# A change to a kernel

A Trainium2 kernel in raw Bass. Each change is traced through the code before it is run; then its result is given, and at the end why.

## The inputs

From the reference program:

~~~python
kernel_name = 'mk_hybrid_d1_jaxref_r8_52f1ac'
~~~

The reference program's inputs, by name, type and shape:

~~~text
L0_attn_a_x: float32 [1, 2048, 256]
L0_attn_a_Wq: float32 [256, 256]
L0_attn_a_bq: float32 [256]
L0_attn_a_Wk: float32 [64, 256]
L0_attn_a_bk: float32 [64]
L0_attn_a_Wv: float32 [64, 256]
L0_attn_a_bv: float32 [64]
L0_attn_a_Wo: float32 [256, 256]
L0_attn_a_bo: float32 [256]
L0_attn_b_Wq: float32 [256, 256]
L0_attn_b_Wk: float32 [256, 256]
L0_attn_b_Wv: float32 [256, 256]
L0_attn_b_Wo: float32 [256, 256]
L0_ffn_gate_W_packed: int32 [2048, 128]
L0_ffn_gate_scales: float32 [2048, 8]
L0_ffn_up_W_packed: int32 [2048, 128]
L0_ffn_up_scales: float32 [2048, 8]
L0_ffn_down_W_packed: int32 [256, 1024]
L0_ffn_down_scales: float32 [256, 64]
~~~

## The kernel

This version passes the check below. Parts that the changes do not touch are left out, as marked.

~~~python
from contextlib import ExitStack
import numpy as np
import concourse.bass as bass
from concourse import mybir
F32 = mybir.dt.float32
F32R = mybir.dt.float32r
I32 = mybir.dt.int32
BF16 = mybir.dt.bfloat16
ALU = mybir.AluOpType
ACT = mybir.ActivationFunctionType
AX = mybir.AxisListType
P = 128
S = 2048
D = 256
NB = S // P
KC = D // P
TW = 512
NT = S // TW
BT = TW // P
HD = 16
NHEAD = 16
GH = 4
NG = NHEAD // GH
QROWS = 3 * HD
MROW = 2 * QROWS
F = 2048
NF = F // P
BLK = 32
EPS = 1e-5
SCALE = HD ** -0.5
NEG_BIG = -3.0e38
VC = 32
WCH = 6 * P
class Tools:
    phases = 0
    whole = None
    def __init__(self, nc, ctx):
        self.nc, self.ctx = nc, ctx
        Tools.phases += 1
        self.at = Tools.phases
    def sb(self, name, shape, dt=F32):
        return self.ctx.enter_context(self.nc.sbuf_tensor(f"{name}_{self.at}", shape, dt))
    def ps(self, name, shape, dt=F32):
        return self.ctx.enter_context(self.nc.psum_tensor(f"{name}_{self.at}", shape, dt))
    def sem(self, name):
        return Tools.whole.enter_context(self.nc.semaphore(f"{name}_{self.at}"))
# ... lines 47 to 49 left out
def split3(pe, out, lhs, rhs, start, stop):
    (lh, ll), (rh, rl) = lhs, rhs
    pe.matmul(out, ll, rh, start=start, stop=False)
    pe.matmul(out, lh, rl, start=False, stop=False)
    return pe.matmul(out, lh, rh, start=False, stop=stop)
def setup_phase(nc, io, per):
    with ExitStack() as ctx:
        t = Tools(nc, ctx)
        nat = t.sb("w_natural", [P, 13, D])
        ps = [t.ps(f"wt_ps{i}", [P, KC, P]) for i in range(4)]
        s_w, s_x, s_id, s_t, s_h, s_l, s_m = (t.sem(n) for n in
                                              ("s_w", "s_x", "s_id", "s_t", "s_h", "s_l", "s_m"))
        chunks = per["chunks"]
        block = ctx.enter_context(nc.Block())
# ... lines 64 to 90 left out
        def _(pool):
            ident, mask = per["ident"], per["mask"]
# ... lines 93 to 101 left out
            last = mask[:, TW - P:TW]
# ... lines 103 to 113 left out
        def _(pe):
            pe.wait_ge(s_id, 1)
            pe.wait_ge(s_w, 16 * n_w)
            for c in range(len(chunks)):
                if c >= 4:
                    pe.wait_ge(s_l, c - 3)
                for k in range(KC):
                    last = pe.transpose(ps[c % 4][:, k, :], nat[:, c, k * P:(k + 1) * P], per["ident"][:, :])
# ... lines 122 to 145 left out
class Dequant:
    def __init__(self, t, io, per):
        self.io, self.per = io, per
        NI = 3 * P
        self.pk = [t.sb(f"packed{i}", [P, NI], I32) for i in range(2)]
        self.mg = t.sb("magnitude", [P, NI, 2], I32)
        self.sg = t.sb("signbit", [P, NI, 2], I32)
        self.r1 = t.sb("over4", [P, NI * 2])
        self.r2 = t.sb("over6", [P, NI * 2])
        self.mf = t.sb("magnitude_f", [P, NI * 2])
        self.sf = t.sb("sign_f", [P, NI * 2])
        self.wv = t.sb("w_values", [P, 2 * NI])
        self.wt = t.sb("w_turned", [P, 2 * NI])
        self.st = [t.sb(f"w_parts{i}", [P, 2, WCH], F32R) for i in range(2)]
        self.s_ld = [t.sem(f"s_dq_ld{i}") for i in range(2)]
        self.s_st = [t.sem(f"s_dq_st{i}") for i in range(2)]
        self.s_x, self.s_y, self.s_c, self.s_wv, self.s_hl = (t.sem(n) for n in ("s_dq_x", "s_dq_y", "s_dq_c", "s_dq_wv", "s_dq_hl"))
    def load(self, sp, i, j):
        n, b, io = i * NDQ + j, j % 2, self.io
        hold(sp, self.per, self.s_x, i * NDQ + max(j - 1, 0))
        for m, w in enumerate(("gate", "up")):
            sp.dma_start(self.pk[b][:, m * P:(m + 1) * P],
                         io[w].rearrange("(n p) k -> n p k", p=P)[bass.ds(n, 1), :, :].rearrange("o p k -> p (o k)")).then_inc(self.s_ld[b], 16)
        sp.dma_start(self.pk[b][:, 2 * P:3 * P].rearrange("p (h k) -> p h k", h=2),
                     io["down"].rearrange("(h p) k -> p h k", p=P)[:, :, bass.ds(n * 64, 64)]).then_inc(self.s_ld[b], 16)
# ... lines 171 to 183 left out
    def transpose(self, pe, i, j, out):
        hold(pe, self.per, self.s_wv, i * NDQ + (j + 1))
        for c in range(6):
            last = pe.transpose(out[:, c // 4, (c % 4) * P:(c % 4 + 1) * P], self.wv[:, c * P:(c + 1) * P], self.per["ident"][:, :])
        return last
# ... lines 189 to 191 left out
    def values(self, pool, i, s_e, count):
        flat = lambda x: x[:, :, :].rearrange("p n k -> p (n k)")
        r1, r2, mf, sf = self.r1[:, :], self.r2[:, :], self.mf[:, :], self.sf[:, :]
        CH = 6
        for j in range(NDQ):
            n, b = i * NDQ + j, j % 2
            done = [0]
            def step(op):
                op.then_inc(self.s_c, 1)
# ... lines 201 to 203 left out
            pool.tensor_copy(mf, flat(self.mg)).then_inc(self.s_c, 1)
            done[0] += 1
            step(pool.tensor_scalar(sf, flat(self.sg), -1.0, 0.5, ALU.mult, ALU.add))
            hold(pool, self.per, self.s_y, n + 1)
            step(pool.tensor_tensor(r1, r1, r2, ALU.add))
            step(pool.tensor_tensor(mf, mf, r1, ALU.add))
            step(pool.tensor_tensor(mf, mf, sf, ALU.mult))
            sc = self.per["scales"][:, bass.ds(n, 1), :].rearrange("p o s -> p (o s)")
            pool.tensor_tensor(self.wv[:, :].rearrange("p (s n) -> p s n", n=BLK),
                               self.mf[:, :].rearrange("p (s n) -> p s n", n=BLK),
                               sc.unsqueeze(2).to_broadcast([P, 24, BLK]), ALU.mult).then_inc(self.s_wv, 1)
            hold(pool, self.per, s_e, count(j))
            hold(pool, self.per, self.s_st[b], i * (16 * NDQ // 2) + 16 * (j // 2))
            pool.tensor_copy(self.st[b][:, 0, :], self.wt[:, :]).then_inc(self.s_c, 1)
            hold(pool, self.per, self.s_c, (n + 1) * CH)
            pool.tensor_tensor(self.st[b][:, 1, :], self.wt[:, :], self.st[b][:, 0, :].bitcast(F32),
                               ALU.subtract).then_inc(self.s_hl, 1)
            hold(pool, self.per, self.s_hl, n + 1)
            pool.dma_start(self.per["w_scr"][bass.ds(n, 1), :, :].rearrange("o p n -> p (o n)"),
                           self.st[b][:, :, :].bitcast(F32).rearrange("p a n -> p (a n)")).then_inc(self.s_st[b], 16)
    def stored(self, pool):
# ... lines 225 to 319 stand in the diff
        if rope:
# ... lines 321 to 346 stand in the diff
                a, r = ps[2 * (n % 2)], ps[2 * (n % 2) + 1]
                for out, rotated in ((a, False), (r, True)) if rope else ((a, False),):
                    for k in range(KC):
                        o = rot if rotated else at
# ... lines 351 to 382 stand in the diff
                                             in1=per["cos"][0:rows, cols], op0=ALU.add, op1=ALU.mult).then_inc(s_c, 1)
# ... lines 384 to 414 stand in the diff
                else:
# ... lines 416 to 449 stand in the diff
GROUP_M = [("M", t, qb, h, c) for t in range(NT) for qb in range(BT) for h in range(GH) for c in range(t + 1)]
def attention_plan(extra):
    def tagged(u, nxt, items):
        out = []
        for x in items:
            out.append(("M", u) + x[1:] + (nxt,))
            if x[2:] == (BT - 1, GH - 1, x[1]):
                out.append(("R", u, x[1], nxt))
        return out
    before = tagged(0, 1, GROUP_M[:LEAD])
    maxima = tagged(0, 0, GROUP_M[LEAD:]) + tagged(1, 0, GROUP_M) + tagged(0, 1, GROUP_M[:LEAD])
    steps = [(u, t, kb) for u in range(2) for t in range(NT) for kb in range(BT * (t + 1))]
    def m_cost(t, qb, c):
        return COL0 + (TW if c < t else (qb + 1) * P)
    m_all = sum(m_cost(t, qb, c) for _, t, qb, h, c in GROUP_M)
    m_lead = sum(m_cost(t, qb, c) for _, t, qb, h, c in GROUP_M[:LEAD])
    cost = [0]
    for t in range(NT):
        for kb in range(BT * (t + 1)):
            cost.append(cost[-1] + COL0 + TW - P * max(0, kb - BT * t))
    plan, late, held, at, done = [], [], [], 0, 0
    for n, (u, t, kb) in enumerate(steps):
        s = n % (len(steps) // 2) + 1
        if s <= KNEE:
            upto = u * m_all + (m_all - m_lead) * cost[s] / cost[KNEE]
        else:
            upto = u * m_all + (m_all - m_lead) + m_lead * (cost[s] - cost[KNEE]) / (cost[-1] - cost[KNEE])
# ... lines 477 to 479 left out
        held, part = [], []
# ... lines 481 to 493 left out
        late.append([("PV", u, t, kb)] + ([("O", u, t)] if kb == BT * (t + 1) - 1 else []))
    for x in late:
        plan += x
    out, wait = [], []
    for x in plan:
        if x[0] == "O":
            wait.append([x, 0])
            continue
        out.append(x)
        if x[0] == "PV" and wait:
            wait[0][1] += 1
            if wait[0][1] == 1:
                out.append(wait.pop(0)[0])
    out += held + [x for x, _ in wait]
    return before, out
class Heads:
    def __init__(self, t_, per, layer):
        self.per, self.layer = per, layer
        self.shared = layer == "a"
        self.NKP = 1 if self.shared else 2
        self.qt = [t_.sb(f"qt{u}", [P, 2, S], F32R) for u in range(2)]
# ... lines 515 to 549 stand in the diff
def attention_phase(nc, io, per, layer, heads):
    shared, NKP, qt, kt, vg = heads.shared, heads.NKP, heads.qt, heads.kt, heads.vg
    extra = layer == "a"
    with ExitStack() as ctx:
        t_ = Tools(nc, ctx)
        NPR = 3
        pr = [t_.sb(f"probs{i}", [P, GH, TW]) for i in range(NPR)]
        junk = [t_.sb(f"masked{i}", [P, TW]) for i in range(3)]
        mp = [t_.sb(f"chunk_max{i}", [P, BT, GH, NT]) for i in range(2)]
        neg = [t_.sb(f"neg_max{i}", [P, BT, GH]) for i in range(2)]
        ot = t_.sb("o_t", [P, TW])
        rc = t_.sb("recip", [P, BT * GH])
        dq = Dequant(t_, io, per) if extra else None
        ps_s = [t_.ps(f"ps_s{p}", [P, 2, TW]) for p in range(2)]
        ring = [t_.ps(f"ring{i}", [P, TW]) for i in range(3)]
        ps_o = t_.ps("ps_o", [P, TW])
        s_qk = [t_.sem(f"s_qk{u}") for u in range(2)]
        s_vg = [t_.sem(f"s_vg{u}") for u in range(2)]
        s_rf, s_rd, s_neg, s_s, s_e, s_pv, s_ot, s_rc = (t_.sem(n) for n in (
            "s_ring_full", "s_ring_done", "s_neg", "s_scores", "s_exp", "s_pv", "s_ot", "s_recip"))
        before, plan = attention_plan(extra)
# ... lines 571 to 584 left out
        def last_row(x):
            rows = [y for y in scored if y[0] == "R"]
            j = rows.index(x)
            return scored[rows[j - 2]] + 1 if j >= 2 else 0
        block = ctx.enter_context(nc.Block())
# ... lines 590 to 592 left out
        def _(sp):
            with sp.Fori(0, TURNS) as i:
                for u, g in ((1, i * 2 + 1), (0, (TURNS - 1 - i) * 2)):
# ... lines 596 to 599 left out
                    done = scored[first]
# ... lines 601 to 610 left out
        def _(pe):
            def scores_for_max(x, n):
# ... lines 613 to 615 left out
                pe.matmul(ring[n % 3][:, 0:w], qt[u][0:MROW, h // 2, q0:q0 + P],
                          kt[u][(h // 2) % NKP][h % 2][0:MROW, c * TW:c * TW + w], start=True, stop=True).then_inc(s_rf, 1)
            def rows(x):
                _, u, t, _ = x
                for p in range(2):
                    for b in range(BT):
                        last = pe.transpose(ps_s[0][0:2, p, b * P:(b + 1) * P], neg[t % 2][:, b, 2 * p:2 * p + 2],
# ... lines 623 to 634 left out
            with pe.Fori(0, TURNS) as i:
                n_rows = 0
                for x in plan:
# ... lines 638 to 653 left out
                    elif x[0] == "S":
# ... lines 655 to 660 left out
                        for h in range(2):
                            last = pe.matmul(ps_s[p][:, h, 0:TW - w0], kt[u][p % NKP][h][:, kb * P:(kb + 1) * P],
                                             qt[u][:, p, t * TW + w0:(t + 1) * TW],
                                             start=True, stop=kb < BT * t)
                        if kb >= BT * t:
                            for h in range(2):
                                last = pe.matmul(ps_s[p][:, h, 0:P], per["ident_bf"][:, :], per["mask_t"][:, :],
                                                 start=False, stop=True)
                        last.then_inc(s_s, 1)
                    elif x[0] == "PV":
# ... lines 671 to 678 left out
                        for h in range(GH):
                            v = vg[u][:, kb, 0:VC] if shared else vg[u][:, kb, h * VC:(h + 1) * VC]
                            last = pe.matmul(ps_o[32 * h:32 * h + VC, w0:TW], v, pr[n][:, h, w0:TW],
                                             start=kb == 0, stop=kb == BT * (t + 1) - 1)
                        last.then_inc(s_pv, 1)
                    elif x[0] == "O":
                        _, u, t = x
                        pe.wait_ge(s_ot, i * NTL + (u * NT + t + 1))
                        for b in range(BT):
                            last = pe.transpose(ring[n % 3][:, b * P:(b + 1) * P], ot[:, b * P:(b + 1) * P], per["ident"][:, :])
                        last.then_inc(s_rf, 1)
        @block.scalar
        def _(act):
            def rows(x):
# ... lines 693 to 728 left out
        def _(dve):
            def chunk_max(x, n):
                _, u, t, qb, h, c, _ = x
                dst = mp[t % 2][:, qb, h, c:c + 1]
# ... lines 733 to 748 left out
            with dve.Fori(0, TURNS) as i:
                for x in [x for x in plan if x[0] in "MOX"]:
# ... lines 751 to 764 left out
                    else:
# ... lines 766 to 768 left out
                        dve.reciprocal(rc[:, :].rearrange("p (q h) -> p q h", q=BT), o[:, :, :, HD]).then_inc(s_rc, 1)
                        dve.wait_ge(s_rc, i * NTL + (k + 1))
                        dst = per["att"][:, t * BT:(t + 1) * BT, bass.ds((i * 2 + u) * (GH * HD), GH * HD)]
                        dve.tensor_tensor(dst.rearrange("p b (h d) -> p b h d", h=GH), o[:, :, :, 0:HD],
                                          rc[:, :].rearrange("p (q h) -> p q h", q=BT).unsqueeze(3).to_broadcast([P, BT, GH, HD]),
                                          ALU.mult).then_inc(s_rd, 1)
def output_phase(nc, io, per, layer):
    wo = 3 * P if layer == "a" else 6 * P
    with ExitStack() as ctx:
        t = Tools(nc, ctx)
        ps = [t.ps(f"at_ps{i}", [P, KC, P]) for i in range(2)]
        po = [t.ps(f"o_ps{i}", [P, D]) for i in range(2)]
        at = [t.sb(f"att_t{i}", [P, 2, KC, P], F32R) for i in range(2)]
        s_t, s_h, s_l, s_o, s_x, s_b = (t.sem(n) for n in ("s_t", "s_h", "s_l", "s_o", "s_x", "s_b"))
        att, x, wt = per["att"], per["x"], per["wt_" + layer]
        block = ctx.enter_context(nc.Block())
        @block.tensor
        def _(pe):
            def turn(b):
                if b >= 2:
                    pe.wait_ge(s_l, b - 1)
                for k in range(KC):
                    last = pe.transpose(ps[b % 2][:, k, :], att[:, b, k * P:(k + 1) * P], per["ident"][:, :])
                last.then_inc(s_t, 1)
            turn(0)
            for b in range(NB):
                if b + 1 < NB:
                    turn(b + 1)
                pe.wait_ge(s_l, b + 1)
                if b >= 2:
                    pe.wait_ge(s_x, b - 1)
                for k in range(KC):
                    a = at[b % 2]
                    last = split3(pe, po[b % 2][:, :], (a[:, 0, k, :], a[:, 1, k, :]),
                                  (wt[:, 0, k, wo:wo + D], wt[:, 1, k, wo:wo + D]), k == 0, k == KC - 1)
                last.then_inc(s_o, 1)
        @block.scalar
        def _(act):
            for b in range(NB):
                act.wait_ge(s_t, b + 1)
                if b >= 2:
                    act.wait_ge(s_o, b - 1)
                act.activation(at[b % 2][:, 0, :, :], ps[b % 2][:, :, :], ACT.Copy).then_inc(s_h, 1)
        def add(dve, b):
            dve.wait_ge(s_o, b + 1)
            if layer == "a":
                dve.wait_ge(s_b, b + 1)
            dve.tensor_tensor(x[:, b, :], x[:, b, :], po[b % 2][:, :], ALU.add).then_inc(s_x, 1)
        @block.vector
        def _(dve):
            for b in range(NB):
                dve.wait_ge(s_h, b + 1)
                dve.tensor_tensor(at[b % 2][:, 1, :, :], ps[b % 2][:, :, :], at[b % 2][:, 0, :, :].bitcast(F32),
                                  ALU.subtract).then_inc(s_l, 1)
                if b:
                    add(dve, b - 1)
            add(dve, NB - 1)
        @block.gpsimd
        def _(pool):
            for b in range(NB if layer == "a" else 0):
                pool.tensor_tensor(x[:, b, :], x[:, b, :], per["bo"][:, :], ALU.add).then_inc(s_b, 1)
def mlp_phase(nc, io, per, store):
    LAG = 2
    with ExitStack() as ctx:
        t = Tools(nc, ctx)
# ... lines 834 to 841 stand in the diff
        NI = 3
        ih = [t.sb(f"inter_hi{i}", [P, TW], F32R) for i in range(NI)]
        il = [t.sb(f"inter_lo{i}", [P, TW], F32R) for i in range(NI)]
        s_w = per["s_w"]
        s_gu, s_sq, s_arg, s_th, s_gl, s_i, s_ih, s_il, s_d, s_dx, s_out = (t.sem(n) for n in (
            "s_gu", "s_sq", "s_arg", "s_tanh", "s_gelu", "s_inter", "s_ih", "s_il", "s_down", "s_dx", "s_out"))
        block = ctx.enter_context(nc.Block())
        C = 0.7978845608028654
        B = 0.044715
        @block.sync
        def _(sp):
            for n in range(NF):
                sp.dma_start(w[:, n, :, :].bitcast(F32).rearrange("p a n -> p (a n)"), per["w_scr"][n, :, :]).then_inc(s_w[n], 16)
            if store:
                ov = io["out"].rearrange("o (b p) d -> p (o b) d", p=P)
                with sp.Fori(0, NT) as i:
                    hold(sp, per, s_dx, i + 1)
                    sp.dma_start(ov[:, bass.ds(i * BT, BT), :], per["x"][:, bass.ds(i * BT, BT), :]).then_inc(s_out, 16)
# ... lines 860 to 879 stand in the diff
                        for k in range(KC):
                            o = (2 * m + k) * P
                            last = split3(pe, out[:, :], (w[:, n, 0, o:o + P], w[:, n, 1, o:o + P]),
                                          ln.parts(k, cols), k == 0, k == KC - 1)
                    last.then_inc(s_gu, 1)
                    if n >= LAG:
# ... lines 886 to 895 stand in the diff
                    act.activation(ta[n % 2][:, :], ps_g[n % 2][:, :], ACT.Square, scale=B ** 0.5).then_inc(s_sq, 1)
                def third(n):
                    act.wait_ge(s_i, i * NF + n + 1)
                    act.wait_ge(s_d, i * NF + max(n - NI + 1, 0))
                    act.activation(ih[n % NI][:, :], ti[n % 2][:, :], ACT.Copy).then_inc(s_ih, 1)
                for n in range(NF):
                    first(n)
                    act.wait_ge(s_arg, i * NF + n + 1)
                    act.wait_ge(s_gl, i * NF + max(n - 1, 0))
# ... lines 905 to 917 stand in the diff
                    dve.wait_ge(s_th, i * NF + n + 1)
                    dve.scalar_tensor_tensor(out=tb[b][:, :], in0=tb[b][:, :], scalar=1.0, in1=ps_g[b][:, :],
                                             op0=ALU.add, op1=ALU.mult).then_inc(s_gl, 1)
                    dve.wait_ge(s_gl, i * NF + n + 1)
# ... lines 922 to 930 stand in the diff
                for n in range(NF):
                    pool.wait_ge(s_ih, i * NF + n + 1)
                    pool.tensor_tensor(il[n % NI][:, :], ti[n % 2][:, :], ih[n % NI][:, :].bitcast(F32),
                                       ALU.subtract).then_inc(s_il, 1)
def attend(nc, io, per, layer, heads):
    with ExitStack() as ctx:
        per["att"] = Tools(nc, ctx).sb("attended", [P, NB, D])
        attention_phase(nc, io, per, layer, heads)
        output_phase(nc, io, per, layer)
def build(nc, io):
    Tools.phases = 0
    with ExitStack() as ctx:
        Tools.whole = ctx
        t = Tools(nc, ctx)
        per = {
            "x": t.sb("x", [P, NB, D]),
            "wt_b": t.sb("w_t_b", [P, 2, KC, 8 * P], F32R),
            "ident": t.sb("ident", [P, P]),
            "mask": t.sb("mask", [P, TW]),
            "ident_bf": t.sb("ident_bf", [P, P], BF16),
            "mask_t": t.sb("mask_t", [P, P], BF16),
            "q_scr": nc.dram_tensor("q_scr", (NHEAD, QROWS, S), F32, kind="Internal").ap(),
            "k_scr": nc.dram_tensor("k_scr", (NHEAD, QROWS, S), F32, kind="Internal").ap(),
            "v_scr_a": nc.dram_tensor("v_scr_a", (NB, P, NG * VC), F32, kind="Internal").ap(),
            "v_scr_b": nc.dram_tensor("v_scr_b", (NB, P, NHEAD * VC), F32, kind="Internal").ap(),
            "w_scr": nc.dram_tensor("w_scr", (NF, P, 2 * WCH), F32, kind="Internal").ap(),
            "held": t.sem("s_held"), "s_w": [t.sem(f"s_w{n}") for n in range(NF)], "nkv_a": NG, "nkv_b": NHEAD,
# ... lines 958 to 963 left out
        with ExitStack() as first:
# ... lines 965 to 967 left out
            heads = Heads(e, per, "a")
# ... lines 969 to 976 left out
        with ExitStack() as second:
            heads = Heads(Tools(nc, second), per, "b")
# ... lines 979 to 993 left out
def kernel(**inputs):
# ... lines 995 to 998 left out
    for key, a in [(k, inputs[n]) for k, n in _NAMES.items()] + list(shape_constants().items()):
        a = np.ascontiguousarray(a)
        arrays[f"in_{key}"] = a
        io[key] = nc.dram_tensor(f"in_{key}", a.shape, mybir.dt.from_np(a.dtype), kind="ExternalInput").ap()
    io["out"] = nc.dram_tensor("out", (1, S, D), F32, kind="ExternalOutput").ap()
# ... lines 1004 to 1006 left out
~~~

## The check

Each version is built for the chip and then run in the instruction-level simulator with its race detector on. The run must end, and the outputs must be finite and agree with the reference within bounds. A version can fail by a data race, a semaphore race, a deadlock, NaN or inf, wrong values, a read of memory that it has not written, or a refusal by the build. The simulator fills memory that was never written with NaN and refuses most reads of bytes that still belong to an earlier tile. The race detector takes semaphore waits and drains, with what follows from them, as order. Queue order serves between TensorE's matmuls and transposes, except in the row-tile case below; on another engine it does not order a compute instruction's write after an earlier compute instruction's read, whatever the distance. It also counts as data races, when nothing orders them, two engines on one PSUM bank and 32-partition quadrant, reads included; two matmuls from different row tiles of one tiling mode into one bank and quadrant; and two Pool instructions in which different Q7 cores both read or both write the same 16 partitions, the cores being counted from each operand's start partition. A wait on an engine's compute instruction covers its earlier compute instructions. Most reads of SBUF or PSUM bytes last written under another tensor's name are refused, padding included.

## Change 1, to the kernel above

~~~diff
--- before.py
+++ after.py
@@ -225,95 +225,82 @@
         for b in range(2):
             pool.wait_ge(self.s_st[b], 16 * (NF // 2))
 class NormT:
-    def __init__(self, nc, t, per, ps):
-        self.nc, self.per, self.ps = nc, per, ps
+    def __init__(self, nc, t, per, slots):
+        self.nc, self.per, self.slots = nc, per, slots
         self.xnt = t.sb("xnt", [P, 2, KC, S], F32R)
-        self.xn = [t.sb(f"xn{i}", [P, BT, D]) for i in range(2)]
+        self.xn = t.sb("xn", [P, BT, D])
         self.st = t.sb("ln_stats", [P, NB, 6])
         self.mv = t.sb("ln_meanvar", [P, NB, 2])
-        self.sm = t.sb("ln_small", [P, 4, NB])
-        self.s_c, self.s_sq, self.s_xn, self.s_t, self.s_h, self.s_l = (
-            t.sem(n) for n in ("ln_c", "ln_sq", "ln_xn", "ln_t", "ln_h", "ln_l"))
-    def vector(self, dve):
-        x, st, mv, sm = self.per["x"], self.st, self.mv, self.sm
-        for b in range(NB):
+        self.sm = t.sb("ln_small", [P, 3, NB])
+        self.s_c, self.s_xn, self.s_t, self.s_h, self.s_l = (t.sem(n) for n in ("ln_c", "ln_xn", "ln_t", "ln_h", "ln_l"))
+    def stats(self, dve, tile):
+        x, st, mv = self.per["x"], self.st, self.mv
+        blocks = range(tile * BT, (tile + 1) * BT)
+        done = tile * 14
+        def chained(op, k):
+            op.then_inc(self.s_c, 1)
+            dve.wait_ge(self.s_c, done + k)
+        for b in blocks:
             op = dve.bn_stats(st[:, b, :], x[:, b, :])
-        op.then_inc(self.s_c, 1)
-        dve.wait_ge(self.s_c, 1)
-        for b in range(NB):
+        chained(op, 1)
+        for b in blocks:
             op = dve.bn_aggr(mv[:, b, :], st[:, b, :])
-        op.then_inc(self.s_c, 1)
-        dve.wait_ge(self.s_c, 2)
-        ve, sd, r, rstd = (sm[:, j, :] for j in range(4))
-        dve.tensor_scalar(ve, mv[:, :, 1], EPS, None, ALU.add).then_inc(self.s_c, 1)
-        dve.wait_ge(self.s_sq, 1)
-        dve.reciprocal(r, sd).then_inc(self.s_c, 1)
-        dve.wait_ge(self.s_c, 4)
-        dve.tensor_tensor(r, ve, r, ALU.mult).then_inc(self.s_c, 1)
-        dve.wait_ge(self.s_c, 5)
-        dve.scalar_tensor_tensor(out=sd, in0=r, scalar=1.0, in1=sd, op0=ALU.mult, op1=ALU.add).then_inc(self.s_c, 1)
-        dve.wait_ge(self.s_c, 6)
-        dve.tensor_scalar(sd, sd, 0.5, None, ALU.mult).then_inc(self.s_c, 1)
-        dve.wait_ge(self.s_c, 7)
-        dve.reciprocal(rstd, sd).then_inc(self.s_c, 1)
-        dve.wait_ge(self.s_c, 8)
-        def norm(tile, par):
-            for b in range(BT):
-                blk = tile * BT + b
-                dve.tensor_scalar(self.xn[par][:, b, :], x[:, blk, :], mv[:, blk, 0:1], sm[:, 3, blk:blk + 1],
-                                  ALU.subtract, ALU.mult).then_inc(self.s_xn, 1)
-        norm(0, 0)
-        norm(1, 1)
-        for tile in range(NT):
-            for k in range(KC):
-                n = tile * KC + k
-                dve.wait_ge(self.s_h, n + 1)
-                sl = (slice(None), slice(None))
-                dve.tensor_tensor(self.xnt[:, 1, k, tile * TW:(tile + 1) * TW], self.ps[n % 4][:, :],
-                                  self.xnt[:, 0, k, tile * TW:(tile + 1) * TW].bitcast(F32),
-                                  ALU.subtract).then_inc(self.s_l, 1)
-            if tile + 2 < NT:
-                norm(tile + 2, tile % 2)
-    def scalar(self, act):
-        act.wait_ge(self.s_c, 3)
-        act.activation(self.sm[:, 1, :], self.sm[:, 0, :], ACT.Sqrt).then_inc(self.s_sq, 1)
-        for tile in range(NT):
-            for k in range(KC):
-                n = tile * KC + k
-                act.wait_ge(self.s_t, n + 1)
-                act.activation(self.xnt[:, 0, k, tile * TW:(tile + 1) * TW], self.ps[n % 4][:, :],
-                               ACT.Copy).then_inc(self.s_h, 1)
-    def tensor(self, pe):
-        for tile in range(NT):
-            pe.wait_ge(self.s_xn, (tile + 1) * BT)
-            for k in range(KC):
-                n = tile * KC + k
-                if n >= 4:
-                    pe.wait_ge(self.s_l, n - 3)
-                for b in range(BT):
-                    op = pe.transpose(self.ps[n % 4][:, b * P:(b + 1) * P],
-                                      self.xn[tile % 2][:, b, k * P:(k + 1) * P], self.per["ident"][:, :])
-                op.then_inc(self.s_t, 1)
+        chained(op, 2)
+        c = slice(tile * BT, (tile + 1) * BT)
+        ve, y, r = (self.sm[:, k, c] for k in range(3))
+        chained(dve.tensor_scalar(ve, mv[:, c, 1], EPS, None, ALU.add), 3)
+        chained(dve.tensor_scalar(r.bitcast(I32), ve.bitcast(I32), 1, None, ALU.logical_shift_right), 4)
+        chained(dve.tensor_scalar(y.bitcast(I32), r.bitcast(I32), -1.0, float(0x5F375A00), ALU.mult, ALU.add), 5)
+        for k in range(3):
+            chained(dve.tensor_tensor(r, ve, y, ALU.mult), 6 + 3 * k)
+            chained(dve.scalar_tensor_tensor(out=r, in0=r, scalar=-0.5, in1=y, op0=ALU.mult, op1=ALU.mult), 7 + 3 * k)
+            chained(dve.scalar_tensor_tensor(out=y, in0=r, scalar=1.5, in1=y, op0=ALU.add, op1=ALU.mult), 8 + 3 * k)
+    def norm(self, dve, tile):
+        for b in range(BT):
+            blk = tile * BT + b
+            if tile:
+                dve.wait_ge(self.s_t, blk - BT + 1)
+            dve.tensor_scalar(self.xn[:, b, :], self.per["x"][:, blk, :], self.mv[:, blk, 0:1],
+                              self.sm[:, 1, blk:blk + 1], ALU.subtract, ALU.mult).then_inc(self.s_xn, 1)
+    def turn(self, pe, blk):
+        pe.wait_ge(self.s_xn, blk + 1)
+        n = len(self.slots)
+        if blk >= n:
+            pe.wait_ge(self.s_l, blk - n + 1)
+        for k in range(KC):
+            op = pe.transpose(self.slots[blk % n][:, k, :], self.xn[:, blk % BT, k * P:(k + 1) * P], self.per["ident"][:, :])
+        op.then_inc(self.s_t, 1)
+    def part(self, hl, blk):
+        return self.xnt[:, hl, :, blk * P:(blk + 1) * P]
+    def high(self, act, blk):
+        act.wait_ge(self.s_t, blk + 1)
+        act.activation(self.part(0, blk), self.slots[blk % len(self.slots)][:, :, :], ACT.Copy).then_inc(self.s_h, 1)
+    def low(self, dve, blk):
+        dve.wait_ge(self.s_h, blk + 1)
+        dve.tensor_tensor(self.part(1, blk), self.slots[blk % len(self.slots)][:, :, :], self.part(0, blk).bitcast(F32),
+                          ALU.subtract).then_inc(self.s_l, 1)
     def wait_tile(self, eng, tile):
-        eng.wait_ge(self.s_l, (tile + 1) * KC)
+        eng.wait_ge(self.s_l, (tile + 1) * BT)
     def parts(self, k, cols):
         return self.xnt[:, 0, k, cols], self.xnt[:, 1, k, cols]
 def project_phase(nc, io, per, layer, heads):
     rope = layer == "a"
     with ExitStack() as ctx:
         t = Tools(nc, ctx)
-        ps = [t.ps(f"pj_ps{i}", [P, TW]) for i in range(8)]
-        ln = NormT(nc, t, per, ps[0:4])
+        ps = [t.ps(f"pj_ps{i}", [P, TW]) for i in range(6)]
+        lnp = [t.ps(f"ln_ps{i}", [P, KC, P]) for i in range(2)]
+        ln = NormT(nc, t, per, lnp)
         nbuf = 3
         hi = [t.sb(f"qk_hi{i}", [P, TW], F32R) for i in range(nbuf)]
         lo = [t.sb(f"qk_lo{i}", [P, TW], F32R) for i in range(nbuf)]
         NV = per["nkv_" + layer]
-        vst = [t.sb(f"v_out{i}", [P, NV, VC]) for i in range(2)]
+        VB = 2
+        vst = [t.sb(f"v_out{i}", [P, VB, NV, VC]) for i in range(2)]
         if rope:
             ra = [t.sb(f"rope_a{i}", [P, TW]) for i in range(2)]
             rb = [t.sb(f"rope_b{i}", [P, TW]) for i in range(2)]
-        s_p, s_a, s_hi, s_lo, s_v, s_vo, s_c, s_pf = (t.sem(n) for n in
-                                                ("s_p", "s_a", "s_hi", "s_lo", "s_v", "s_vo", "s_c", "s_pf"))
+        s_p, s_a, s_hi, s_lo, s_v, s_vo, s_c, s_pf, s_g0 = (t.sem(n) for n in (
+            "s_p", "s_a", "s_hi", "s_lo", "s_v", "s_vo", "s_c", "s_pf", "s_group0"))
         s_out = [t.sem(f"s_out{i}") for i in range(nbuf)]
         s_vd = [t.sem(f"s_vd{i}") for i in range(2)]
         wt = per["wt_" + layer]
@@ -321,26 +308,42 @@
             feats = [("q", 0, P, 0, 0), ("q", P, P, P, 1), ("k", 2 * P, 64, 2 * P, 2)]
             vcol, vn = 2 * P + 64, 64
         else:
-            b0 = 0
-            feats = [("q", b0, P, 0, 0), ("q", b0 + P, P, 0, 1), ("k", b0 + 2 * P, P, 0, 0), ("k", b0 + 3 * P, P, 0, 1)]
-            vcol, vn = b0 + 4 * P, D
+            feats = [("q", 0, P, 0, 0), ("q", P, P, 0, 1), ("k", 2 * P, P, 0, 0), ("k", 3 * P, P, 0, 1)]
+            vcol, vn = 4 * P, D
         steps = [(tile, f) for tile in range(NT) for f in range(len(feats))]
         q_scr, k_scr, v_scr = per["q_scr"], per["k_scr"], per["v_scr_" + layer]
-        block = ctx.enter_context(nc.Block())
-        seen = {}
-        order = []
-        for n in range(len(steps)):
-            b = n % nbuf
-            seen[b] = seen.get(b, 0) + 1
-            order.append((n, b, seen[b]))
+        items = []
+        for tile in range(NT):
+            qk = [("qk", tile * len(feats) + f) for f in range(len(feats))]
+            v = [("v", tile * BT + b) for b in range(BT)]
+            items.append([x for pair in zip(qk, v) for x in pair] + v[len(qk):])
+        def run(main, beside):
+            for tile in range(NT):
+                for place, item in enumerate(items[tile]):
+                    main(item, lambda: beside(tile + 1, place) if tile + 1 < NT else None)
         def w(hl, k, at, n, rot=False):
             return (per["wrot"] if rot else wt)[:, hl, k, at:at + n]
+        block = ctx.enter_context(nc.Block())
         @block.tensor
         def _(pe):
-            ln.tensor(pe)
-            pe.wait_ge(ln.s_l, NT * KC)
-            for n, (tile, f) in enumerate(steps):
+            def main(item, beside):
+                beside()
+                kind, n = item
+                if kind == "v":
+                    if n % BT == 0:
+                        ln.wait_tile(pe, n // BT)
+                    if n >= 2:
+                        pe.wait_ge(s_vo, n - 1)
+                    cols = slice(n * P, (n + 1) * P)
+                    for k in range(KC):
+                        last = split3(pe, ps[4 + n % 2][:, 0:vn], ln.parts(k, cols),
+                                      (w(0, k, vcol, vn), w(1, k, vcol, vn)), k == 0, k == KC - 1)
+                    last.then_inc(s_v, 1)
+                    return
+                tile, f = steps[n]
                 _, at, rows, rot, _ = feats[f]
+                if f == 0:
+                    ln.wait_tile(pe, tile)
                 cols = slice(tile * TW, (tile + 1) * TW)
                 if n >= 2:
                     pe.wait_ge(s_pf if rope else s_lo, n - 1)
@@ -351,32 +354,45 @@
                         last = split3(pe, out[0:rows, :], (w(0, k, o, rows, rotated), w(1, k, o, rows, rotated)),
                                       ln.parts(k, cols), k == 0, k == KC - 1)
                 last.then_inc(s_p, 1)
-            for blk in range(NB):
-                if blk >= 2:
-                    pe.wait_ge(s_vo, blk - 1)
-                cols = slice(blk * P, (blk + 1) * P)
-                for k in range(KC):
-                    last = split3(pe, ps[4 + blk % 2][:, 0:vn], ln.parts(k, cols),
-                                  (w(0, k, vcol, vn), w(1, k, vcol, vn)), k == 0, k == KC - 1)
-                last.then_inc(s_v, 1)
+            def beside(tile, place):
+                if 2 <= place < 2 + BT:
+                    ln.turn(pe, tile * BT + place - 2)
+            for b in range(BT):
+                ln.turn(pe, b)
+            run(main, beside)
         @block.vector
         def _(dve):
+            ln.stats(dve, 0)
+            ln.norm(dve, 0)
             for i in range(2):
-                dve.memset(vst[i][:, :, :], 0.0).then_inc(s_c, 1)
+                dve.memset(vst[i][:, :, :, :], 0.0).then_inc(s_c, 1)
+            for b in range(BT):
+                ln.low(dve, b)
             dve.wait_ge(s_c, 2)
             for i in range(2):
-                dve.memset(vst[i][:, :, HD:HD + 1], 1.0).then_inc(s_c, 1)
+                dve.memset(vst[i][:, :, :, HD:HD + 1], 1.0).then_inc(s_c, 1)
             dve.wait_ge(s_c, 4)
-            ln.vector(dve)
-            c = 4
-            for n, (tile, f) in enumerate(steps):
+            def main(item, beside):
+                kind, n = item
+                if kind == "v":
+                    dve.wait_ge(s_v, n + 1)
+                    m = n // VB
+                    if m >= 2:
+                        dve.wait_ge(s_vd[m % 2], 16 * (m // 2))
+                    src = ps[4 + n % 2][:, 0:vn].rearrange("p (h d) -> p h d", d=HD)
+                    dst = vst[m % 2][:, n % VB, :, 0:HD]
+                    if rope:
+                        dve.tensor_tensor(dst, src, per["bv"][:, :].rearrange("p (h d) -> p h d", d=HD), ALU.add).then_inc(s_vo, 1)
+                    else:
+                        dve.tensor_copy(dst, src).then_inc(s_vo, 1)
+                    beside()
+                    return
+                tile, f = steps[n]
                 _, _, rows, _, fb = feats[f]
                 cols = slice(tile * TW, (tile + 1) * TW)
-                b, use = order[n][1:]
                 a, r = ps[2 * (n % 2)], ps[2 * (n % 2) + 1]
                 dve.wait_ge(s_p, n + 1)
                 if rope:
-                    src = ra[n % 2]
                     if n >= 2:
                         dve.wait_ge(s_lo, n - 1)
                     dve.scalar_tensor_tensor(out=ra[n % 2][0:rows, :], in0=a[0:rows, :], scalar=per["bias"][0:rows, fb, 0:1],
@@ -384,31 +400,35 @@
                     dve.scalar_tensor_tensor(out=rb[n % 2][0:rows, :], in0=r[0:rows, :], scalar=per["bias"][0:rows, fb, 1:2],
                                              in1=per["sin"][0:rows, cols], op0=ALU.add, op1=ALU.mult).then_inc(s_pf, 1)
                     dve.wait_ge(s_pf, n + 1)
-                    dve.tensor_tensor(src[0:rows, :], ra[n % 2][0:rows, :], rb[n % 2][0:rows, :], ALU.add).then_inc(s_a, 1)
-                    full = src
+                    dve.tensor_tensor(ra[n % 2][0:rows, :], ra[n % 2][0:rows, :], rb[n % 2][0:rows, :], ALU.add).then_inc(s_a, 1)
+                    beside()
                 else:
-                    full = a
-                dve.wait_ge(s_hi, n + 1)
-                op = dve.tensor_tensor(lo[b][0:rows, :], full[0:rows, :], hi[b][0:rows, :].bitcast(F32), ALU.subtract)
-                op.then_inc(s_lo, 1)
-            for blk in range(NB):
-                dve.wait_ge(s_v, blk + 1)
-                if blk >= 2:
-                    dve.wait_ge(s_vd[blk % 2], 16 * (blk // 2))
-                src = ps[4 + blk % 2][:, 0:vn].rearrange("p (h d) -> p h d", d=HD)
-                dst = vst[blk % 2][:, :, 0:HD]
-                if rope:
-                    dve.tensor_tensor(dst, src, per["bv"][:, :].rearrange("p (h d) -> p h d", d=HD), ALU.add).then_inc(s_vo, 1)
-                else:
-                    dve.tensor_copy(dst, src).then_inc(s_vo, 1)
+                    beside()
+                    dve.wait_ge(s_hi, n + 1)
+                    dve.tensor_tensor(lo[n % nbuf][0:rows, :], a[0:rows, :], hi[n % nbuf][0:rows, :].bitcast(F32),
+                                      ALU.subtract).then_inc(s_lo, 1)
+            def beside(tile, place):
+                if place == 0:
+                    ln.stats(dve, tile)
+                elif place == 1:
+                    ln.norm(dve, tile)
+                if 3 <= place < 3 + BT:
+                    ln.low(dve, tile * BT + place - 3)
+                if place == len(items[0]) - 1:
+                    for b in range(place - 2, BT):
+                        ln.low(dve, tile * BT + b)
+            run(main, beside)
         @block.scalar
         def _(act):
-            ln.scalar(act)
-            for n, (tile, f) in enumerate(steps):
-                rows = feats[f][2]
-                b, use = order[n][1:]
-                if use > 1:
-                    act.wait_ge(s_out[b], 48 * (use - 1))
+            def main(item, beside):
+                beside()
+                kind, n = item
+                if kind == "v":
+                    return
+                rows = feats[steps[n][1]][2]
+                b = n % nbuf
+                if n >= nbuf:
+                    act.wait_ge(s_out[b], 48 * (n // nbuf))
                 if rope:
                     act.wait_ge(s_a, n + 1)
                     src = ra[n % 2]
@@ -416,34 +436,55 @@
                     act.wait_ge(s_p, n + 1)
                     src = ps[2 * (n % 2)]
                 act.activation(hi[b][0:rows, :], src[0:rows, :], ACT.Copy).then_inc(s_hi, 1)
-        s_g0 = t.sem("s_group0")
+            def beside(tile, place):
+                if 2 <= place < 2 + BT:
+                    ln.high(act, tile * BT + place - 2)
+            for b in range(BT):
+                ln.high(act, b)
+            run(main, beside)
         @block.gpsimd
         def _(pool):
-            heads.clear(pool)
+            heads.clear(pool, 0)
+            for n, (tile, f) in enumerate(steps if rope else []):
+                rows = feats[f][2]
+                pool.wait_ge(s_hi, n + 1)
+                pool.tensor_tensor(lo[n % nbuf][0:rows, :], ra[n % 2][0:rows, :], hi[n % nbuf][0:rows, :].bitcast(F32),
+                                   ALU.subtract).then_inc(s_lo, 1)
+            heads.clear(pool, 1)
         @block.sync
         def _(sp):
-            for n, (tile, f) in enumerate(steps):
-                kind, _, rows, _, ft = feats[f]
-                b = order[n][1]
-                sp.wait_ge(s_lo, n + 1)
-                h0 = 8 * (ft % 2) if kind == "q" or not rope else 0
-                nh = rows // HD
-                scr = q_scr if kind == "q" else k_scr
-                rows3 = (lo, hi, hi) if kind == "q" else (hi, lo, hi)
-                for j, part in enumerate(rows3):
-                    sp.dma_start(scr[h0:h0 + nh, j * HD:(j + 1) * HD, tile * TW:(tile + 1) * TW],
-                                 part[b][0:rows, :].bitcast(F32)).then_inc(s_out[b], 16)
-            for b in range(nbuf):
-                sp.wait_ge(s_out[b], 48 * seen[b])
-            sp.wait_ge(heads.s_clr, heads.n_clear())
-            heads.load_qk(sp, 0, 0, s_g0)
-            for blk in range(NB):
-                sp.wait_ge(s_vo, blk + 1)
-                sp.dma_start(v_scr[blk, :, :], vst[blk % 2][:, :, :].rearrange("p h d -> p (h d)")).then_inc(s_vd[blk % 2], 16)
+            def stored(upto):
+                for b in range(nbuf):
+                    sp.wait_ge(s_out[b], 48 * len(range(b, upto, nbuf)))
+            for tile in range(NT):
+                for kind, n in items[tile]:
+                    if kind == "v":
+                        if n % VB == VB - 1:
+                            m = n // VB
+                            sp.wait_ge(s_vo, n + 1)
+                            sp.dma_start(v_scr[m * VB:(m + 1) * VB, :, :].rearrange("b p n -> p b n"),
+                                         vst[m % 2][:, :, :, :].rearrange("p b h d -> p b (h d)")).then_inc(s_vd[m % 2], 16)
+                        continue
+                    kind, _, rows, _, ft = feats[steps[n][1]]
+                    b = n % nbuf
+                    sp.wait_ge(s_lo, n + 1)
+                    h0 = 8 * (ft % 2) if kind == "q" or not rope else 0
+                    nh = rows // HD
+                    scr = q_scr if kind == "q" else k_scr
+                    rows3 = (lo, hi, hi) if kind == "q" else (hi, lo, hi)
+                    for j, part in enumerate(rows3):
+                        sp.dma_start(scr[h0:h0 + nh, j * HD:(j + 1) * HD, tile * TW:(tile + 1) * TW],
+                                     part[b][0:rows, :].bitcast(F32)).then_inc(s_out[b], 16)
+            sp.wait_ge(heads.s_clr[0], heads.n_clear)
+            early = (NT - 1) * TW
+            stored((NT - 1) * len(feats))
+            heads.load_qk(sp, 0, 0, s_g0, slice(0, early))
             for b in range(2):
-                sp.wait_ge(s_vd[b], 16 * (NB // 2))
+                sp.wait_ge(s_vd[b], 16 * (NB // VB // 2))
             heads.load_v(sp, 0, 0, s_g0)
-            sp.wait_ge(s_g0, heads.n_qk + 16)
+            stored(len(steps))
+            heads.load_qk(sp, 0, 0, s_g0, slice(early, S))
+            sp.wait_ge(s_g0, 2 * heads.n_qk + 16)
 LEAD = 64
 KNEE = 23
 COL0 = 80
@@ -515,35 +556,34 @@
         self.kt = [[[t_.sb(f"kt{u}{p}{h}", [P, S], F32R) for h in range(2)] for p in range(self.NKP)] for u in range(2)]
         self.VW = VC if self.shared else GH * VC
         self.vg = [t_.sb(f"vg{u}", [P, NB, self.VW]) for u in range(2)]
-        self.s_clr = t_.sem("s_clear")
+        self.s_clr = [t_.sem(f"s_clear{u}") for u in range(2)]
+        self.n_clear = 5 * self.NKP + 1
         self.n_qk = 16 * (4 + 2 * self.NKP)
-    def clear(self, pool):
-        flat = [x for unit in self.kt for pair in unit for x in pair]
+    def clear(self, pool, u):
+        sem = self.s_clr[u]
+        flat = [x for pair in self.kt[u] for x in pair]
         n = 0
-        for x in [x[:, :] for x in flat] + [x[:, :, :] for x in self.qt]:
-            pool.memset(x.bitcast(F32), 0.0).then_inc(self.s_clr, 1)
+        for x in [x[:, :] for x in flat] + [self.qt[u][:, :, :]]:
+            pool.memset(x.bitcast(F32), 0.0).then_inc(sem, 1)
             n += 1
-        pool.wait_ge(self.s_clr, n)
+        pool.wait_ge(sem, n)
         for k, x in enumerate(flat):
-            pool.memset(x[MROW:MROW + k % 2 + 1, :].bitcast(F32), 1.0).then_inc(self.s_clr, 1)
+            pool.memset(x[MROW:MROW + k % 2 + 1, :].bitcast(F32), 1.0).then_inc(sem, 1)
             n += 1
-        pool.wait_ge(self.s_clr, n)
+        pool.wait_ge(sem, n)
         for x in flat[1::2]:
-            pool.memset(x[MROW:MROW + 1, :].bitcast(F32), 0.0).then_inc(self.s_clr, 1)
-            n += 1
-        return n
-    def n_clear(self):
-        return 4 * self.NKP * 2 + 2 + 2 * self.NKP
-    def load_qk(self, sp, u, g, sem):
+            pool.memset(x[MROW:MROW + 1, :].bitcast(F32), 0.0).then_inc(sem, 1)
+        pool.wait_ge(sem, self.n_clear)
+    def load_qk(self, sp, u, g, sem, cols=slice(0, S)):
         for p in range(2):
             for h in range(2):
-                sp.dma_start(self.qt[u][QROWS * h:QROWS * (h + 1), p, :].bitcast(F32),
-                             self.per["q_scr"][bass.ds(g * GH + (2 * p + h), 1), :, :].rearrange("o r s -> r (o s)")).then_inc(sem, 16)
+                sp.dma_start(self.qt[u][QROWS * h:QROWS * (h + 1), p, cols].bitcast(F32),
+                             self.per["q_scr"][bass.ds(g * GH + (2 * p + h), 1), :, cols].rearrange("o r s -> r (o s)")).then_inc(sem, 16)
         for p in range(self.NKP):
             for h in range(2):
                 kh = g * 1 if self.shared else g * GH + (2 * p + h)
-                sp.dma_start(self.kt[u][p][h][QROWS * h:QROWS * (h + 1), :].bitcast(F32),
-                             self.per["k_scr"][bass.ds(kh, 1), :, :].rearrange("o r s -> r (o s)")).then_inc(sem, 16)
+                sp.dma_start(self.kt[u][p][h][QROWS * h:QROWS * (h + 1), cols].bitcast(F32),
+                             self.per["k_scr"][bass.ds(kh, 1), :, cols].rearrange("o r s -> r (o s)")).then_inc(sem, 16)
     def load_v(self, sp, u, g, sem):
         v = self.per["v_scr_" + self.layer].rearrange("b p n -> p b n")
         sp.dma_start(self.vg[u][:, :, :], v[:, :, bass.ds(g * self.VW, self.VW)]).then_inc(sem, 16)
@@ -834,8 +874,8 @@
         w = t.sb("w_mlp", [P, NF, 2, WCH], F32R)
         ps_g = [t.ps(f"ps_g{i}", [P, TW]) for i in range(2)]
         ps_u = [t.ps(f"ps_u{i}", [P, TW]) for i in range(2)]
-        ps_d = t.ps("ps_d", [P, BT, TW])
-        ln = NormT(nc, t, per, ps_g + ps_u)
+        ps_d = t.ps("ps_d", [P, BT, D])
+        ln = NormT(nc, t, per, [t.ps(f"ln_ps{i}", [P, KC, P]) for i in range(2)])
         ta = [t.sb(f"gelu_a{i}", [P, TW]) for i in range(2)]
         tb = [t.sb(f"gelu_b{i}", [P, TW]) for i in range(2)]
         ti = [t.sb(f"inter{i}", [P, TW]) for i in range(2)]
@@ -860,20 +900,24 @@
                 sp.wait_ge(s_out, 16 * NT)
         @block.tensor
         def _(pe):
-            ln.tensor(pe)
-            pe.wait_ge(ln.s_l, NT * KC)
-            with pe.Fori(0, NT) as i:
+            for b in range(BT):
+                ln.turn(pe, b)
+            ln.wait_tile(pe, 0)
+            def tile(i, beside=False):
                 def down(n):
                     pe.wait_ge(s_il, i * NF + n + 1)
                     if n == 0:
                         pe.wait_ge(s_dx, i)
                     for b in range(BT):
                         c = slice(b * P, (b + 1) * P)
-                        last = split3(pe, ps_d[:, b, 0:D], (ih[n % NI][:, c], il[n % NI][:, c]),
-                                      (w[:, n, 0, 4 * P:6 * P], w[:, n, 1, 4 * P:6 * P]), n == 0, n == NF - 1)
+                        last = split3(pe, ps_d[:, b, :], (ih[n % NI][:, c], il[n % NI][:, c]),
+                                      (w[:, n, 0, 4 * P:6 * P], w[:, n, 1, 4 * P:6 * P]), n == 0 and b % 2 == 0,
+                                      n == NF - 1 and b % 2 == 1)
                     last.then_inc(s_d, 1)
-                cols = bass.ds(i * TW, TW)
+                cols = slice(0, TW) if beside else bass.ds(i * TW, TW)
                 for n in range(NF):
+                    if beside and n >= 3 and n - 3 < NB - BT:
+                        ln.turn(pe, BT + n - 3)
                     pe.wait_ge(s_w[n], 32 if store else 16)
                     pe.wait_ge(s_i, i * NF + max(n - 1, 0))
                     for m, out in enumerate((ps_g[n % 2], ps_u[n % 2])):
@@ -886,10 +930,15 @@
                         down(n - LAG)
                 for n in range(NF - LAG, NF):
                     down(n)
+            tile(0, beside=True)
+            ln.wait_tile(pe, NT - 1)
+            with pe.Fori(1, NT) as i:
+                tile(i)
         @block.scalar
         def _(act):
-            ln.scalar(act)
-            with act.Fori(0, NT) as i:
+            for b in range(BT):
+                ln.high(act, b)
+            def tile(i, beside=False):
                 def first(n):
                     act.wait_ge(s_gu, i * NF + n + 1)
                     act.wait_ge(s_th, i * NF + max(n - 1, 0))
@@ -905,13 +954,25 @@
                     act.activation(tb[n % 2][:, :], ta[n % 2][:, :], ACT.Tanh, scale=C).then_inc(s_th, 1)
                     if n:
                         third(n - 1)
+                    if beside and n >= 3 and n - 3 < NB - BT:
+                        ln.high(act, BT + n - 3)
                 third(NF - 1)
+            tile(0, beside=True)
+            with act.Fori(1, NT) as i:
+                tile(i)
         @block.vector
         def _(dve):
-            ln.vector(dve)
-            with dve.Fori(0, NT) as i:
+            ln.stats(dve, 0)
+            ln.norm(dve, 0)
+            for b in range(BT):
+                ln.low(dve, b)
+            def tile(i, beside=False):
                 for n in range(NF):
                     b = n % 2
+                    if beside and n % BT == 1 and n // BT + 1 < NT:
+                        ln.stats(dve, n // BT + 1)
+                    if beside and n % BT == 2 and n // BT + 1 < NT:
+                        ln.norm(dve, n // BT + 1)
                     dve.wait_ge(s_sq, i * NF + n + 1)
                     dve.scalar_tensor_tensor(out=ta[b][:, :], in0=ta[b][:, :], scalar=1.0, in1=ps_g[b][:, :],
                                              op0=ALU.add, op1=ALU.mult).then_inc(s_arg, 1)
@@ -922,9 +983,14 @@
                     dve.wait_ge(s_il, i * NF + max(n - 1, 0))
                     dve.scalar_tensor_tensor(out=ti[b][:, :], in0=ps_u[b][:, :], scalar=0.5, in1=tb[b][:, :],
                                              op0=ALU.mult, op1=ALU.mult).then_inc(s_i, 1)
+                    if beside and n >= 3 and n - 3 < NB - BT:
+                        ln.low(dve, BT + n - 3)
                 dve.wait_ge(s_d, i * NF + NF)
                 x = per["x"][:, bass.ds(i * BT, BT), :]
-                dve.tensor_tensor(x, x, ps_d[:, :, 0:D], ALU.add).then_inc(s_dx, 1)
+                dve.tensor_tensor(x, x, ps_d[:, :, :], ALU.add).then_inc(s_dx, 1)
+            tile(0, beside=True)
+            with dve.Fori(1, NT) as i:
+                tile(i)
         @block.gpsimd
         def _(pool):
             with pool.Fori(0, NT) as i:
~~~

### Trace

1. The diff, hunk by hunk.
- NormT: single `xn`, `sm` with 3 rows, `s_sq` gone; per-tile `stats`/`norm`, per-block `turn`/`high`/`low`, two PSUM slots `[P, KC, P]`.
- project_phase: 6 `pj_ps` and 2 `ln_ps`; `vst` holds two blocks (`VB`); q/k and v items interleave with the next tile's LN; in layer a Pool makes `lo`; SP loads q/k in two column parts.
- Heads: `s_clr` per unit, `n_clear` a number, `load_qk` takes `cols`.
- mlp_phase: `ps_d` `[P, BT, D]`, own LN slots, tile 0 peeled with LN beside it, `Fori(1, NT)`.

2. PSUM space. Project uses 6 + 2 banks. MLP uses `ps_g` and `ps_u` 4, `ps_d` 4×256×4 = 4096 bytes = 2, LN 2: eight. Do two 1 KiB LN slots share a bank? output_phase has `at_ps0`/`at_ps1` of the same shape, and PE writes one there while ACT reads the other unordered; that passes, so such tensors do not share banks.

3. SBUF. Layer b `vst`: 2×(2×16×32×4) = 8192 against 4096 bytes. `xn`: 4096 against 8192. `sm` loses 64. The net is 64 bytes smaller; in layer a and the MLP it also shrinks.

4. stats arithmetic. `done = tile * 14`; counts are 1 to 5, then 6..8, 9..11, 12..14, which is 14 per tile. Every dependent step has `dve.wait_ge(self.s_c, done + k)`, and only the last of the four bn ops increments, which covers the earlier ones. The seed shifts the bits of `ve` as I32, then computes `-r + 0x5F375A00`. The Trainium skill says integer operands are converted to fp32, exact only below 2^24; near 1e9 the rounding is about 64 units in the last place, harmless to a seed. The constant has 23 significant bits plus zeros, and the result stays below 2^31. Three Newton steps, `r=ve*y`, `r=-0.5*r*y`, `y=(r+1.5)*y`, are right; `norm` reads row 1, which is `y`.

5. LN slots. `turn(blk)` waits `s_l >= blk-1`, so `low(blk-2)` is done; low waited on `s_h`, so ACT's read is done too. `norm` block 4 waits `s_t >= 1`, the transpose of block 0 from the same `xn` row. No two engines meet in a bank, and the overwrite of `xn` follows its reader.

6. Project deadlock, layer a, places qk0 v0 qk1 v1 qk2 v2 v3. Place 0: stats(1). Place 1: DVE does v0, then norm(1), needing `s_t` 4 from the prelude; prelude turn(2) needs low(0), which DVE does after norm(0). PE place 2: turn(4) needs `s_xn` 5 from DVE place 1. PE place 4: turn(6) needs `s_l` 5, low(4) at DVE place 3, which needs high(4) at ACT place 2. PE place 5: turn(7) needs low(5) at DVE place 4, after PE's place 4 matmuls; its high(5) sits at ACT place 3. The last low(7) is at place 6, and PE's next `wait_tile` asks `s_l` 8. Every edge points back. Tile 1's norm(2) asks `s_t` 5..8, given by turns 4..7 in tile 0.
Layer b has 8 places; lows fall at 3..6, and `range(5, 4)` at place 7 is empty. DVE calls `beside()` before waiting `s_hi`; low(5) needs high(5), which ACT issues before hi(2). It closes.

7. Is `lo` by Pool safe? Pool waits `s_hi >= n+1`; ACT waited `s_out[b] >= 48*(n//3)`, so the old DMA has read `lo`. `ra` is rewritten only after `s_lo >= n-1`, Pool's own completion, which follows ACT's read. `rb`'s old read precedes `s_a`, then `s_hi`, then `s_lo`. Operands are SBUF at partition 0, so each Q7 core keeps its own 16 partitions.

8. `vst`. Block 4 is m=2 and waits `s_vd[0] >= 16`; SP issues m=0 at v1 after `s_vo` 2. The memsets are fenced by `s_c` 2 and 4 before any v item. Eight stores give 64 per semaphore = `16 * (16//2//2)`. The DMA shapes are [128, 2, NV*32] on both sides.

9. Early q/k load. Layer a: `stored(9)` asks 144 per buffer, while 12 steps are issued in all. Could increments of n=9 fill an unfinished count? hi(9) waits `s_out[0] >= 144`, so its DMAs come only after that; likewise n=10, 11. Layer b asks 192, with n=12 to 14 gated at 192. The final `stored(16)` is 288, 240, 240. Columns 0..1535 were written by tiles 0..2 and are disjoint from tile 3's. The last wait is `2 * n_qk + 16`, the full sum.

10. Clear. NKP=1: 3+2+1 = 6; NKP=2: 5+4+2 = 11; both equal `5*NKP+1`. The partition-96 memsets follow a wait on the whole-tile ones. Unit 1 is cleared with Pool's own final wait inside the Block, and SP in this phase loads only unit 0. The attention lines that load unit 1 are partly left out.

11. MLP `ps_d` flags. Blocks 0 and 1 share a bank. The first matmul of b=0, n=0 starts; b=1 does not. By the Trainium skill's PSUM page, `first_mm` clears the bank's bits over the quadrants written, and a later matmul without it overwrites where the bit is clear; this is the listed idiom with disjoint columns. If b=1 had started, it would have cleared b=0's bits; it does not. The stop flag has no effect there on hardware. Each new tile waits `s_dx >= i`, so DVE has read the bank.

12. MLP LN schedule, tile 0. norm(1) is at DVE n=2, turn(4) at PE n=3, high(4) at ACT n=3 and low(4) at DVE n=3. norm(2) at n=6 asks `s_t` 8, from turn(7) at PE n=6 before its matmuls; that needs `s_l` 6 from low(5), DVE n=4. norm(3) at n=10 asks `s_t` 12, turn(11) at PE n=10, needing low(9) at DVE n=8. turn(15) at n=14 needs `s_l` 14 from low(13), n=12. ACT's third(k-1) needs `s_d` only from down(k-4). No cycle.

13. Peeled tile. With `i = 0` the waits become 0, which hold at once. Tile 0 reads columns 0..511 after `s_l` 4; before the loop `wait_tile(pe, 3)` asks 16. `x` blocks 0..3 are updated after `s_d`, which follows norm(0) through `s_xn`; later norms read blocks 4 up, updated only in later tiles. Pool and SP keep `Fori(0, NT)` and the same counts.

14. Weighing. No printed line yields a failure. The riskiest new access is the accumulation of two blocks in one `ps_d` bank, closed by `n == 0 and b % 2 == 0`; next is reading q/k scratch while tile 3 is stored, closed by the column split and the `s_out` gating. What remains is the handling of int32 immediates by the build and the unseen attention lines. The forecast is a pass.

Verdict before the run: it passes the check (chance of passing: 85 in 100).

### Result

The version passed the check.

## Why change 1 passed

A near version failed with a data race:

~~~text
RaceCondition: Serialization hazard (Pool instruction with Q7 core 0 writing SBUF partitions 96-111 then Pool instruction with Q7 core 6 writing SBUF partitions 96-111): the earlier instruction is Pool instruction #21 and engine Pool is only synchronized with Pool instructions through #20 when the current instruction issues; two Q7 cores both reading, or both writing, the same 16 SBUF partitions at the same time can corrupt data and hang the Pool engine (seen on trn2 hardware). Make the Pool engine wait for the earlier instruction's completion before it issues the current one.
Earlier instruction:
[cut]
~~~

From that version to this one:

~~~diff
--- before.py
+++ after.py
@@ -574,4 +574,5 @@
         for x in flat[1::2]:
             pool.memset(x[MROW:MROW + 1, :].bitcast(F32), 0.0).then_inc(sem, 1)
+        pool.wait_ge(sem, self.n_clear)
     def load_qk(self, sp, u, g, sem, cols=slice(0, S)):
         for p in range(2):
@@ -874,6 +875,6 @@
         ps_g = [t.ps(f"ps_g{i}", [P, TW]) for i in range(2)]
         ps_u = [t.ps(f"ps_u{i}", [P, TW]) for i in range(2)]
-        ps_d = t.ps("ps_d", [P, BT, TW])
-        ln = NormT(nc, t, per, [ps_d[:, b, D:TW].rearrange("p (k n) -> p k n", k=KC) for b in range(BT)])
+        ps_d = t.ps("ps_d", [P, BT, D])
+        ln = NormT(nc, t, per, [t.ps(f"ln_ps{i}", [P, KC, P]) for i in range(2)])
         ta = [t.sb(f"gelu_a{i}", [P, TW]) for i in range(2)]
         tb = [t.sb(f"gelu_b{i}", [P, TW]) for i in range(2)]
@@ -910,6 +911,7 @@
                     for b in range(BT):
                         c = slice(b * P, (b + 1) * P)
-                        last = split3(pe, ps_d[:, b, 0:D], (ih[n % NI][:, c], il[n % NI][:, c]),
-                                      (w[:, n, 0, 4 * P:6 * P], w[:, n, 1, 4 * P:6 * P]), n == 0, n == NF - 1)
+                        last = split3(pe, ps_d[:, b, :], (ih[n % NI][:, c], il[n % NI][:, c]),
+                                      (w[:, n, 0, 4 * P:6 * P], w[:, n, 1, 4 * P:6 * P]), n == 0 and b % 2 == 0,
+                                      n == NF - 1 and b % 2 == 1)
                     last.then_inc(s_d, 1)
                 cols = slice(0, TW) if beside else bass.ds(i * TW, TW)
@@ -986,5 +988,5 @@
                 dve.wait_ge(s_d, i * NF + NF)
                 x = per["x"][:, bass.ds(i * BT, BT), :]
-                dve.tensor_tensor(x, x, ps_d[:, :, 0:D], ALU.add).then_inc(s_dx, 1)
+                dve.tensor_tensor(x, x, ps_d[:, :, :], ALU.add).then_inc(s_dx, 1)
             tile(0, beside=True)
             with dve.Fori(1, NT) as i:
~~~

The easiest place to break is the end of `clear`. MROW is 2 × 48 = 96, so `pool.memset(x[MROW:MROW + 1, :].bitcast(F32), 0.0)` starts at partition 96. Counted from that start, Q7 core 0 does the write; an operand starting at 0 gives partitions 96-111 to core 6.

The change puts more Pool work straight after `clear(pool, 0)`. In layer a this is the `lo` subtraction, with 128 rows from partition 0; in layer b it is the whole-tile memset of `clear(pool, 1)`. Waiting on `s_hi` orders Pool after ScalarE, not after its own memset. The closing `pool.wait_ge(sem, self.n_clear)` supplies that order.

The near version lacks that line. Its message names core 0, then core 6, both writing 96-111, with Pool synchronized only through #20 and #21 open. The pair is cut; likely it is the zero memset and the first `lo` subtraction, since in layer a `clear(pool, 0)` has one such memset. The deciding rule is in the message, and the Trainium skill agrees that consecutive Pool instructions are no barrier between Q7 cores.

Before the change, `clear` ran once and ended Pool's work in that Block, so nothing followed its last memset there.

On a chip. No chip run of this version is shown, and a pass in the simulator leaves that open.

The trace in hindsight. The forecast was right, but its reasons close the real risk only in part. Step 10 recounts 6 and 11 correctly and mentions "Pool's own final wait", yet ties it to unit 1 rather than to the Q7 cores of the next Pool instruction. Step 7 has each core keep "its own 16 partitions" for `lo`, true of that operand, but does not set it against the memset at 96 before it. Step 14 ranks the `ps_d` bank as riskiest.

Step 4 is false in "23 significant bits": 0x5F375A00 runs from bit 30 to bit 9, which is 22; it still fits fp32 exactly. Step 13 says too much in "the waits become 0": with `i = 0` that holds for some waits, such as `pe.wait_ge(s_dx, i)`, while those on `i * NF + n + 1` become `n + 1`.

Step 2 inferred separate banks from the passing code, and step 14 left open integer immediates and unseen attention lines; the pass settles these for the checker.

To carry over. When a change places Pool work after a Pool instruction whose operand starts at a nonzero partition, count the Q7 cores from each operand's start and look for a wait on Pool's own last instruction between the two.
